# A change to a kernel

A Trainium2 kernel in raw Bass for eight cores. Each change is traced through the code before it is run; then its result is given, and at the end why.

## The inputs

From the reference program:

~~~python
kernel_name = 'mk_conv_seq_d4_conv_nchw384_r4_48164e'
~~~

The reference program's inputs, by name, type and shape, before any split over the cores:

~~~text
x: float32 [16, 96, 16, 16]
L0_conv_norm1_w: float32 [96]
L0_conv_norm2_w: float32 [96]
L0_conv_w_qkv: float32 [96, 288]
L0_conv_b_qkv: float32 [288]
L0_conv_w_proj: float32 [96, 96]
L0_conv_b_proj: float32 [96]
L0_conv_w_mlp1: float32 [96, 384]
L0_conv_b_mlp1: float32 [384]
L0_conv_w_mlp2: float32 [384, 96]
L0_conv_b_mlp2: float32 [96]
L1_conv_weight: float32 [96, 1, 3, 3]
L1_conv_bias: float32 [96]
L2_conv_W1: float32 [8, 96]
L2_conv_W2_1: float32 [8, 12]
L2_conv_W2_2: float32 [8]
L2_conv_W3: float32 [8, 96]
L2_conv_Wfc: float32 [96, 24]
L3_conv_g1: float32 [96]
L3_conv_b1: float32 [96]
L3_conv_Wc: float32 [96, 16, 3, 3]
L3_conv_g2: float32 [96]
L3_conv_b2: float32 [96]
L3_conv_w_fc1: float32 [96, 384]
L3_conv_b_fc1: float32 [384]
L3_conv_w_fc2: float32 [384, 96]
L3_conv_b_fc2: float32 [96]
~~~

## The kernel

This version passes the check below. Parts that the changes do not touch are left out, as marked.

~~~python
from contextlib import ExitStack
import numpy as np
import concourse.bass as bass
from concourse import mybir
F32 = mybir.dt.float32
F32R = mybir.dt.float32r
I32 = mybir.dt.int32
ALU = mybir.AluOpType
ACT = mybir.ActivationFunctionType
AX = mybir.AxisListType
CORES = 8
BATCH, DIM, SIDE = 16, 96, 16
IMGS = BATCH // CORES
PIX = SIDE * SIDE
HEADS, WIN, SHIFT = 8, 8, 4
HD = DIM // HEADS
WTOK = WIN * WIN
WSIDE = SIDE // WIN
NWIN = WSIDE * WSIDE
HPAIRS = HEADS // 2
DVE_KEYS, ACT_KEYS = (3, 1), (2, 3)
HROWS = 32
OUTR = HPAIRS * HROWS
HID = 4 * DIM
MT = HID // 128
GROUPS = 6
GC = DIM // GROUPS
ITERS = 25
EPS = 1e-6
LN_EPS = 1e-5
TINY = 2.0 ** -60
INV_EPS = float(np.float32(1.0) / np.float32(EPS))
RANK = 8
GROWS = 32
PAIRS = GROUPS // 2
PCH = 2 * GC
SLOTS = 4
HALF = SLOTS * GC
BLK = SIDE // 2
OUTER = BLK + 1
PADW = SIDE + 2
BCOL = BLK * BLK
OCOL = OUTER * OUTER
PIXELS = [(r, c) for r in range(2) for c in range(2)]
NEAR = [(dy, dx) for dy in range(2) for dx in range(2)]
FACTOR_GROUPS = ((0, 1), (2, 3), (4, 5))
RATIO_GROUPS = ((0, 2), (1, 3), (4, 5))
FACTOR_PLACE = {g: (c, h) for c, pair in enumerate(FACTOR_GROUPS) for h, g in enumerate(pair)}
RATIO_PLACE = {g: (c, h) for c, pair in enumerate(RATIO_GROUPS) for h, g in enumerate(pair)}
FOUR, TWO = slice(0, 2), slice(2, 3)
PARTS = (FOUR, TWO)
PART_GROUPS = ((0, 1, 2, 3), (4, 5))
SCALE = float(HD) ** -0.5
UNROLL = ((0, SHIFT, SIDE - SHIFT), (SIDE - SHIFT, 0, SHIFT))
FIX = 2.0 ** -16
BOUND = 2.0 ** 15
WMIN = 2.0 ** -14
SQRT2 = float(np.float32(np.sqrt(2.0)))
LN_EXP_SET, SIGMOID_SET, GELU_SET = 6, 2, 10
V_N1, V_N2, V_BQ, V_BK, V_BV, V_BPROJ, V_BM2, V_L1B, V_G2, V_B2, V_BF2, V_W21 = range(12)
V_L1W = 12
V_W1 = V_L1W + 9
V_W3 = V_W1 + GROWS
V_BM1 = V_W3 + GROWS
# ... lines 65 to 67 left out
V_HM = V_B1 + 1
V_PM = V_HM + GROWS
V_GS = V_PM + PAIRS
V_N = V_GS + 1
C_ID = 0
C_SLOT = C_ID + 128
C_RECROW = C_SLOT + 2 * PCH
C_RECCOL = C_RECROW + 128
C_COLMASK = C_RECCOL + 128
C_PLACE = C_COLMASK + PAIRS * GC
C_PLACEONE = C_PLACE + GC + GROUPS * PCH
C_BACK = C_PLACEONE + 3 * GC
C_HEADS = C_BACK + SLOTS * PCH
C_CENTRE = C_HEADS + HROWS
C_N = C_CENTRE + DIM
# ... lines 83 to 110 left out
def program(nc, t):
    ctx = ExitStack()
    with ctx:
        def sb(name, shape, dt=F32):
            return ctx.enter_context(nc.sbuf_tensor(name, shape, dt))
        image = [ctx.enter_context(nc.psum_tensor(f"image{j}", [128, PAIRS, 512], F32)) for j in range(IMGS)]
        bank = [image[i // PAIRS][:, i % PAIRS] for i in range(IMGS * PAIRS)]
        bank += [ctx.enter_context(nc.psum_tensor(f"sums{j}", [128, 512], F32))[:, :] for j in range(IMGS)]
        vec = sb("vec", [128, V_N])
        con = sb("con", [128, C_N])
        wrow = sb("wrow", [DIM, GC * 9])
        wqkv = sb("wqkv", [DIM, 3 * DIM])
# ... lines 123 to 134 left out
        def place(g, c):
            at = C_PLACE + GC + g * PCH - c * GC
            return con[0:DIM, at:at + PCH]
        def place_sum(c):
            at = C_PLACEONE + GC - c * GC
            return con[0:DIM, at:at + PCH]
        def back(s):
            return con[:, C_BACK + s * PCH:C_BACK + s * PCH + PCH]
        def v(col, n=1, rows=DIM):
            return vec[0:rows, col:col + n]
        xw = sb("xw", [DIM, IMGS, PIX])
        x = sb("x", [DIM, IMGS, PIX])
        xn = sb("xn", [DIM, IMGS, PIX])
        sq = sb("sq", [DIM, IMGS, PIX])
        qs = sb("qs", [DIM, IMGS, PIX])
        ks = sb("ks", [DIM, IMGS, PIX])
        kb = sb("kb", [DIM, IMGS, HEADS, PIX])
        vb = sb("vb", [128, IMGS, NWIN, OUTR])
        sx = sb("sx", [128, IMGS * 2, HEADS, WTOK])
        mx = sb("mx", [128, IMGS * 2, HEADS])
        rsum = sb("rsum", [OUTR, IMGS, PIX])
        pbias = sb("pbias", [DIM, 1])
        bk_heads = sb("bk_heads", [DIM, HEADS])
        pt = sb("pt", [128, IMGS * 2, HPAIRS, 128])
        ao = sb("ao", [OUTR, IMGS, PIX])
        hid = sb("hid", [128, IMGS, MT, PIX])
# ... lines 161 to 202 left out
        names = """ld_xw ld_x ld_vec ld_wqkv ld_wrow ld_con ld_w96 ld_w128 ld_wfc out_done mean_made vb_zero xq_zero tap w_tot
            ld_band
            a_sq a_var a_ln a_rs a_xn w_fold w_inv w_sums w_rec w_abs w_norm m1_fold
            b_qk b_kn b_qn b_v b_q b_kh b_kb b_ka b_kp b_va b_s b_mx b_sub b_exp b_pt b_pta b_ptd b_sums b_ln b_rs b_o b_ao b_pb b_pbs b_pr b_h
            c_sq c_var c_ln c_rs c_xn d_f1 d_g d_f2 d_x1 d_clip d_int d_gt d_qn d_hi d_lo diag_made
            f_c f_y f_pool g_mm g_cmb g_log g_lgs f_s
            h_c h_zc h_sq h_sq_act h_var h_ln h_rs h_g h_xm h_sum h_put h_s1 h_s1r h_nx h_init rec0 r0
# ... lines 210 to 212 left out
        S = {n: ctx.enter_context(nc.semaphore(n)) for n in names}
        block = ctx.enter_context(nc.Block())
        def tokens(w):
            return slice(w * WTOK, w * WTOK + WTOK)
        def full(a):
            return a[tuple(slice(None) for _ in a.shape)]
        def made_values(j, e):
            return bank[VAL[j]][64 * e:64 * e + 64, 0:NWIN * DIM // 2].rearrange("p (w g s) -> p w g s", w=NWIN, g=HPAIRS)
        def own_values(j, e):
            return vb[64 * e:64 * e + 64, j].rearrange("p w (g s) -> p w g s", g=HPAIRS)[:, :, :, e * HD:e * HD + HD]
        def pixels(tile, j):
            return tile[:, j].rearrange("p r c -> p (r c)")
        def half_parts(h):
            return slice(h * HALF, h * HALF + HALF)
        def parity(tile, j, row, col):
            return tile[:, j].rearrange("p (i r k c) -> p i r k c", r=2, k=BLK, c=2)[:, :, row, :, col]
        def outer(cols, dy, dx):
            return cols.rearrange("p (i k) -> p i k", i=OUTER)[:, dy:dy + BLK, dx:dx + BLK]
        def square(cols):
            return cols.rearrange("p (i k) -> p i k", i=BLK)
        def recon_of(j, chunks):
            return image[j][:, chunks, 0:OCOL]
        def corr_of(j, chunks):
            return image[j][:, chunks, 0:BCOL]
        QK, VAL, SCORE, PROB, OUT, SUMS, PROJ, WTOT = (0, 1), (2, 3), (4, 5, 6, 7), (0, 1, 2, 3), (4, 6), (5, 7), (0, 1), 6
        VAR_A, VAR_C = (6, 7), (0, 2)
        F1, F2 = ((1, 3, 4), (6, 7, 0)), (5, 6)
        TAPS, GATE, BIAS = (5, 4), 7, 5
        LN1, PUT, PUT_SUM = (3, 4), (5, 6), (7, 3)
        SUM = (6, 7)
        BACK, LN2 = (0, 3), (1, 4)
        K1, K2, FILL = ((2, 0, 6), (5, 3, 7)), (1, 4), 2
        sums = [bank[SUM[j]][:, 0:BCOL] for j in range(IMGS)]
        def sums_over(j, chunks):
            return sums[j].unsqueeze(1).to_broadcast([128, chunks.stop - chunks.start, BCOL])
        def load_functions(act, which):
            act.add_instruction(mybir.InstLoadActFuncSet(act_func_set_id=which, name=nc.get_next_instruction_name(),
                                                         engine=mybir.EngineType.Activation))
        @block.sync
        def _(sp):
            def load(dst, src):
                sp.dma_start(full(dst), full(t[src])).then_inc(S["ld_" + src], 16)
            load(xw, "xw")
            load(vec, "vec")
            sp.wait_ge(S["ld_xw"], 16)
            sp.wait_ge(S["ld_wqkv"], 16)
            sp.wait_ge(S["ld_vec"], 16)
            load(wrow, "wrow")
            load(con, "con")
            load(band, "band")
            load(w128, "w128")
            load(x, "x")
            load(w96, "w96")
            load(wfc, "wfc")
            for j in range(IMGS):
                sp.wait_ge(S["k_out"], j + 1)
                sp.dma_start(t["out"][:, j], out_t[:, j]).then_inc(S["out_done"], 16)
            sp.wait_ge(S["out_done"], 32)
        @block.gpsimd
        def _(pool):
            nc.gpsimd.memset(vb[:, :, :, :], 0.0).then_inc(S["vb_zero"], 1)
            for tile in (xq_high, xq_low):
                nc.gpsimd.memset(tile[:, :, :, :].bitcast(F32), 0.0).then_inc(S["xq_zero"], 1)
            nc.gpsimd.memset(hf[:, :, :, :], 1.0 / DIM).then_inc(S["h_init"], 1)
            pool.wait_ge(S["ld_vec"], 16)
            for j in range(IMGS):
                pool.wait_ge(S["b_kn"], j + 1)
                for h in range(DVE_KEYS[j] + ACT_KEYS[j], HEADS):
                    nc.gpsimd.tensor_scalar(kb[:, j, h, :], ks[:, j, :], v(V_BK), v(V_HM + h), ALU.add, ALU.mult).then_inc(S["b_kp"], 1)
            pool.wait_ge(S["ld_con"], 16)
            pool.wait_ge(S["w_inv"], 1)
            nc.gpsimd.tensor_scalar(wcol[:, :], col_mask, wsum[:, 1:2], 0.0, ALU.mult, ALU.add).then_inc(S["w_sums"], 1)
            nc.gpsimd.tensor_scalar(wpair[:, :], v(V_PM, PAIRS), wsum[:, 1:2], 0.0, ALU.mult, ALU.add).then_inc(S["w_sums"], 1)
            pool.wait_ge(S["w_rec"], 1)
            for c in range(PAIRS):
                pool.wait_ge(S["w_abs"], 2 * c + 2)
                w_in = band[:, 1, c].rearrange("p n o -> p (n o)")
                at = PAIRS * GC + c
                nc.gpsimd.tensor_scalar(w_in, w_in, wrec[:, at:at + 1], 0.0, ALU.mult, ALU.add).then_inc(S["w_norm"], 1)
                w_out = band[:, 0, c].rearrange("p n (s o) -> p (n s) o", o=GC)
                nc.gpsimd.tensor_tensor(w_out, w_out, wrec[:, c * GC:c * GC + GC].unsqueeze(1)
                                        .to_broadcast([128, len(NEAR) * SLOTS, GC]), ALU.mult).then_inc(S["w_norm"], 1)
            pool.wait_ge(S["h_g"], 2)
            nc.gpsimd.tensor_scalar(zx[:, 1], zx[:, 1], v(V_B1), EPS, ALU.add, ALU.max).then_inc(S["h_xm"], 1)
        @block.scalar
        def _(act):
            act.dma_start(full(wqkv), full(t["wqkv"])).then_inc(S["ld_wqkv"], 16)
            load_functions(act, LN_EXP_SET)
            def log_exp(y_out, src, bias, scale, logs, done, n):
                nc.scalar.activation(y_out, src, ACT.Ln, bias=bias).then_inc(S[logs], 1)
                act.wait_ge(S[logs], n)
                nc.scalar.activation(y_out, y_out, ACT.Exp, scale=scale).then_inc(S[done], 1)
            act.wait_ge(S["ld_vec"], 16)
            for j in range(IMGS):
                act.wait_ge(S["a_var"], j + 1)
                log_exp(sq[:, j, :], bank[VAR_A[j]][0:DIM, 0:PIX], EPS, -0.5, "a_ln", "a_rs", j + 1)
            def queries(j):
                act.wait_ge(S["b_qn"], j + 1)
                nc.scalar.activation(qs[:, j, :], qs[:, j, :], ACT.Identity, bias=v(V_BQ)).then_inc(S["b_q"], 1)
            def keys(j):
                act.wait_ge(S["b_kn"], j + 1)
                for h in range(DVE_KEYS[j], DVE_KEYS[j] + ACT_KEYS[j]):
                    nc.scalar.activation(kb[:, j, h, :], ks[:, j, :], ACT.Identity, scale=v(V_HM + h), bias=bk_heads[:, h:h + 1]
                                         ).then_inc(S["b_ka"], 1)
            act.wait_ge(S["b_kh"], 1)
            for j in range(IMGS):
                queries(j)
                keys(j)
            def exps(k):
                act.wait_ge(S["b_sub"], k + 1)
                nc.scalar.activation(sx[:, k], sx[:, k], ACT.Exp, scale=SCALE).then_inc(S["b_exp"], 1)
            def transposed(k):
                act.wait_ge(S["b_pt"], k + 1)
                nc.scalar.copy(pt[:, k].rearrange("p h n -> p (h n)"), bank[PROB[k]][:, :]).then_inc(S["b_pta"], 1)
            def values(j):
                act.wait_ge(S["b_v"], j + 1)
                for e in range(2):
                    nc.scalar.copy(own_values(j, e), made_values(j, e)).then_inc(S["b_va"], 1)
            def reciprocal_sums(j):
                act.wait_ge(S["b_sums"], j + 1)
                log_exp(rsum[:, j, :], bank[SUMS[j]][0:OUTR, 0:PIX], 0.0, -1.0, "b_ln", "b_rs", j + 1)
            exps(0)
            act.wait_ge(S["vb_zero"], 1)
            values(0)
            values(1)
            exps(1)
            transposed(0)
            exps(2)
            exps(3)
            act.wait_ge(S["w_tot"], 1)
            nc.scalar.copy(wrec[:, :], bank[WTOT][:, PIX:PIX + PAIRS * GC + PAIRS]).then_inc(S["w_rec"], 1)
            reciprocal_sums(0)
            reciprocal_sums(1)
            for j in range(IMGS):
                act.wait_ge(S["b_h"], j + 1)
                nc.scalar.square(sq[:, j, :], x[:, j, :]).then_inc(S["c_sq"], 1)
            for j in range(IMGS):
                act.wait_ge(S["c_var"], j + 1)
# ... lines 351 to 358 left out
            def high(j):
                act.wait_ge(S["d_qn"], (j + 1) * 4)
                act.wait_ge(S["xq_zero"], 2)
                nc.scalar.mul(xq_high[:, j, 1:1 + SIDE, 1:1 + SIDE], qn[:, j], FIX).then_inc(S["d_hi"], 1)
            high(0)
            high(1)
            def convolved(j):
                act.wait_ge(S["f_c"], j + 1)
                nc.scalar.activation(y[:, j], bank[TAPS[j]][0:DIM, 0:PIX], ACT.Identity,
                                     bias=l1b[:, 3:4], accum_out=pooled[:, 0, j:j + 1]).then_inc(S["f_y"], 1)
            def gated(j):
                act.wait_ge(S["g_lgs"], j + 1)
                nc.scalar.activation(zs[:, j], y[:, j], ACT.Sigmoid, bias=lgs[:, j:j + 1]
                                     ).then_inc(S["f_s"], 1)
# ... lines 373 to 402 left out
            def centred_square(h):
                act.wait_ge(S["j_c"], h + 1)
                nc.scalar.square(sq2[:, h, :], bank[LN2[h]][0:DIM, 0:PIX]).then_inc(S["j_sq"], 1)
            def log_variance(h):
                act.wait_ge(S["j_var"], h + 1)
                nc.scalar.activation(sq2[:, h, :], bank[LN2[h]][0:DIM, PIX:2 * PIX], ACT.Ln, bias=LN_EPS).then_inc(S["j_ln"], 1)
            def inverse_deviation(h):
                act.wait_ge(S["j_ln"], h + 1)
                nc.scalar.activation(sq2[:, h, :], sq2[:, h, :], ACT.Exp, scale=-0.5).then_inc(S["j_rs"], 1)
            centred_square(0)
            centred_square(1)
# ... lines 414 to 424 left out
        def _(dve):
            link_sem = ctx.enter_context(nc.semaphore("dve_link"))
            count = [0]
            def link(ins):
                count[0] += 1
                ins.then_inc(link_sem, 1)
                dve.wait_ge(link_sem, count[0])
            nc.vector.memset(mean_mat, 1.0 / DIM).then_inc(S["mean_made"], 1)
            dve.wait_ge(S["ld_xw"], 16)
            for j in range(IMGS):
                nc.vector.tensor_tensor(sq[:, j, :], xw[:, j, :], xw[:, j, :], ALU.mult).then_inc(S["a_sq"], 1)
            dve.wait_ge(S["ld_vec"], 16)
            dve.wait_ge(S["ld_wqkv"], 16)
            nc.vector.tensor_scalar(wqkv[:, :], wqkv[:, :], v(V_N1), None, ALU.mult).then_inc(S["w_fold"], 1)
            dve.wait_ge(S["ld_wrow"], 16)
            link(nc.vector.scalar_tensor_tensor(out=wabs[:, :], in0=wrow[:, :], scalar=-1.0, in1=wrow[:, :], op0=ALU.mult, op1=ALU.max))
            link(nc.vector.tensor_reduce(wsum[:, 0:1], wabs[:, :], AX.X, ALU.add))
            link(nc.vector.tensor_scalar(wsum[:, 0:1], wsum[:, 0:1], EPS, None, ALU.max))
            nc.vector.reciprocal(wsum[:, 1:2], wsum[:, 0:1]).then_inc(S["w_inv"], 1)
            nc.vector.tensor_scalar(bk_heads[:, :], v(V_HM, HEADS), v(V_BK), None, ALU.mult).then_inc(S["b_kh"], 1)
            def scaled(j):
                dve.wait_ge(S["a_rs"], j + 1)
                dve.wait_ge(S["b_qk"], j + 1)
                for tile, at, done in ((ks, PIX, "b_kn"), (qs, 0, "b_qn")):
                    nc.vector.tensor_tensor(tile[:, j, :], bank[QK[j]][0:DIM, at:at + PIX], sq[:, j, :], ALU.mult).then_inc(S[done], 1)
            def keys(j):
                dve.wait_ge(S["b_kn"], j + 1)
                for h in range(DVE_KEYS[j]):
                    ins = nc.vector.tensor_scalar(kb[:, j, h, :], ks[:, j, :], v(V_BK), v(V_HM + h), ALU.add, ALU.mult)
                ins.then_inc(S["b_kb"], 1)
            def for_values(j):
                nc.vector.tensor_tensor(xn[:, j, :], xw[:, j, :], sq[:, j, :], ALU.mult).then_inc(S["a_xn"], 1)
            scaled(0)
            keys(0)
            for_values(0)
            scaled(1)
            keys(1)
            for_values(1)
            def maxima(k):
                s3 = bank[SCORE[k]][:, :].rearrange("p (h n) -> p h n", h=HEADS)
                dve.wait_ge(S["b_s"], k + 1)
                nc.vector.tensor_reduce(mx[:, k, :], s3, AX.X, ALU.max).then_inc(S["b_mx"], 1)
                dve.wait_ge(S["b_mx"], k + 1)
                nc.vector.tensor_tensor(sx[:, k], s3, mx[:, k, :].unsqueeze(2).to_broadcast([128, HEADS, WTOK]),
                                        ALU.subtract).then_inc(S["b_sub"], 1)
            maxima(0)
            maxima(1)
            maxima(2)
            maxima(3)
            def transposed(k):
                dve.wait_ge(S["b_pt"], k + 1)
                nc.vector.tensor_copy(pt[:, k].rearrange("p h n -> p (h n)"), bank[PROB[k]][:, :]).then_inc(S["b_ptd"], 1)
            transposed(1)
            transposed(2)
            transposed(3)
            def absolute_weights(c, m):
                w = band[:, m, c].rearrange("p n o -> p (n o)").bitcast(I32)
                nc.vector.tensor_scalar(w, w, 0x7FFFFFFF, None, ALU.bitwise_and).then_inc(S["w_abs"], 1)
            def after(n):
                dve.wait_ge(S["tap"], n)
            def over_sums(j):
                dve.wait_ge(S["b_o"], j + 1)
                dve.wait_ge(S["b_rs"], j + 1)
                nc.vector.tensor_tensor(ao[:, j, :], bank[OUT[j]][0:OUTR, 0:PIX], rsum[:, j, :], ALU.mult).then_inc(S["b_ao"], 1)
            def attention_residual(j):
                dve.wait_ge(S["b_pr"], j + 1)
                nc.vector.scalar_tensor_tensor(out=x[:, j, :], in0=bank[PROJ[j]][0:DIM, 0:PIX], scalar=pbias[:, :],
                                               in1=x[:, j, :], op0=ALU.add, op1=ALU.add).then_inc(S["b_h"], 1)
            w9, absw, man, pw, up, sg = vec[0:DIM, V_L1W:V_L1W + 9], *(l1w[:, k, :] for k in range(5))
            nc.vector.scalar_tensor_tensor(out=absw, in0=w9, scalar=-1.0, in1=w9, op0=ALU.mult, op1=ALU.max).then_inc(S["tap"], 1)
            nc.vector.tensor_scalar(man, w9, 0.0, None, ALU.is_gt).then_inc(S["tap"], 1)
            nc.vector.tensor_scalar(sg, w9, 0.0, None, ALU.is_lt).then_inc(S["tap"], 1)
            dve.wait_ge(S["ld_band"], 16)
            absolute_weights(0, 1)
            after(3)
            nc.vector.tensor_scalar(absw, absw, WMIN, 1.0, ALU.max, ALU.min).then_inc(S["tap"], 1)
            nc.vector.tensor_tensor(sg, man, sg, ALU.subtract).then_inc(S["tap"], 1)
            absolute_weights(0, 0)
            after(5)
            nc.vector.tensor_scalar(l1i[:, 0, :], absw.bitcast(I32), 0x7FFFFF, 0x3F800000, ALU.bitwise_and, ALU.bitwise_or).then_inc(S["tap"], 1)
            nc.vector.tensor_scalar(l1i[:, 1, :], absw.bitcast(I32), 0x7F800000, None, ALU.bitwise_and).then_inc(S["tap"], 1)
            absolute_weights(1, 1)
            after(7)
            nc.vector.tensor_scalar(up, l1i[:, 0, :].bitcast(F32), SQRT2, 1.0, ALU.is_gt, ALU.add).then_inc(S["tap"], 1)
            dve.wait_ge(S["b_pb"], 1)
            nc.vector.tensor_tensor(pbias[:, :], bank[PROJ[0]][0:DIM, PIX:PIX + 1], v(V_BPROJ), ALU.add).then_inc(S["b_pbs"], 1)
            over_sums(0)
            after(8)
# ... lines 513 to 515 left out
            dve.wait_ge(S["ld_x"], 16)
            dve.wait_ge(S["b_pbs"], 1)
            attention_residual(0)
            after(9)
            nc.vector.tensor_tensor(pw, pw, sg, ALU.mult).then_inc(S["tap"], 1)
            attention_residual(1)
            dve.wait_ge(S["ld_w96"], 16)
            nc.vector.tensor_scalar(wm1, wm1, v(V_N2), None, ALU.mult).then_inc(S["m1_fold"], 1)
            dve.wait_ge(S["k_bias"], 1)
            nc.vector.tensor_tensor(bf1[:, :], bank[BIAS][:, 0:MT], v(V_BF1, MT, 128), ALU.add).then_inc(S["k_bf"], 1)
            absolute_weights(2, 1)
            absolute_weights(2, 0)
# ... lines 528 to 533 left out
            def diagonal(k):
                return nc.vector.tensor_scalar(diag[:, k, :], con[0:DIM, C_ID:C_ID + DIM], pw[:, k:k + 1], None, ALU.mult)
# ... lines 536 to 550 left out
            def residual(j):
                dve.wait_ge(S["d_f2"], j + 1)
                nc.vector.scalar_tensor_tensor(out=x1[:, j, :], in0=bank[F2[j]][0:DIM, 0:PIX], scalar=v(V_BM2), in1=x[:, j, :],
                                               op0=ALU.add, op1=ALU.add).then_inc(S["d_x1"], 1)
            def clip(j):
                dve.wait_ge(S["d_x1"], j + 1)
                nc.vector.tensor_scalar(x1[:, j, :], x1[:, j, :], -BOUND, BOUND - 1, ALU.max, ALU.min).then_inc(S["d_clip"], 1)
            def to_int(j):
                dve.wait_ge(S["d_clip"], j + 1)
                nc.vector.tensor_scalar(qi[:, j, :], x1[:, j, :], 1.0 / FIX, None, ALU.mult).then_inc(S["d_int"], 1)
# ... lines 561 to 587 left out
            def first_reciprocal(c):
                dve.wait_ge(S["rec0"], 1)
                nc.vector.reciprocal(r0[:, c], image[0][:, c, 0:OCOL]).then_inc(S["r0"], 1)
# ... lines 591 to 594 left out
            def combined(j):
                dve.wait_ge(S["g_mm"], j + 1)
                nc.vector.tensor_scalar(cmb[:, j:j + 1], bank[GATE][0:3 * GROWS, j:j + 1], v(V_GS), None, ALU.mult).then_inc(S["g_cmb"], 1)
            def logits(j):
                dve.wait_ge(S["g_log"], j + 1)
                nc.vector.tensor_copy(lgs[:, j:j + 1], bank[GATE][0:DIM, 8 + j:9 + j]).then_inc(S["g_lgs"], 1)
# ... lines 601 to 630 left out
            def tagged(j, part):
                return PARTS[part], ("four", "two")[part] + str(j)
# ... lines 633 to 699 left out
            for j in range(IMGS):
                dve.wait_ge(S["j_back"], j + 1)
                nc.vector.tensor_tensor(z2[:, j], bank[BACK[j]][0:DIM, 0:PIX], zs[:, j], ALU.add).then_inc(S["j_z2"], 1)
            for h in range(IMGS):
                dve.wait_ge(S["j_rs"], h + 1)
                nc.vector.tensor_tensor(yn[:, h, :], bank[LN2[h]][0:DIM, 0:PIX], sq2[:, h, :], ALU.mult).then_inc(S["j_yn"], 1)
            for h in range(2):
                dve.wait_ge(S["j_c"], h + 1)
                nc.vector.tensor_scalar(z2[:, h, :], z2[:, h, :], v(V_BF2), None, ALU.add).then_inc(S["j_zb"], 1)
            for h in range(2):
                dve.wait_ge(S["k_f2"], h + 1)
                dve.wait_ge(S["j_zb"], h + 1)
                nc.vector.tensor_tensor(out_t[:, h, :], bank[K2[h]][0:DIM, 0:PIX], z2[:, h, :], ALU.add).then_inc(S["k_out"], 1)
        @block.tensor
        def _(pe):
            def keep_busy(products, b, at=0):
                zeros = nc.const_aps.tensor(0.0, [128, 128], F32)
                for _ in range(products):
                    nc.tensor.matmul(bank[b][0:32, at:at + 128], zeros[:, 0:32], zeros, start=True, stop=True)
            keep_busy(9, 4)
            pe.wait_ge(S["mean_made"], 1)
            def mean_square(j):
                pe.wait_ge(S["a_sq"], j + 1)
                nc.tensor.matmul(bank[VAR_A[j]][0:DIM, 0:PIX], mean_mat, sq[:, j, :], start=True, stop=True).then_inc(S["a_var"], 1)
            def project(j):
                if j == 0:
                    pe.wait_ge(S["w_fold"], 1)
                xf = xw[:, j, :]
                nc.tensor.matmul(bank[QK[j]][0:DIM, PIX:2 * PIX], wqkv[:, DIM:2 * DIM], xf, start=True, stop=True)
                nc.tensor.matmul(bank[QK[j]][0:DIM, 0:PIX], wqkv[:, 0:DIM], xf, start=True, stop=True).then_inc(S["b_qk"], 1)
            def project_values(j):
                pe.wait_ge(S["a_xn"], j + 1)
                wv = wqkv[:, 2 * DIM:3 * DIM].rearrange("p (g e s) -> p g e s", g=HPAIRS, e=2)
                for w in range(NWIN):
                    for e in range(2):
                        at = w * DIM // 2
                        mm = nc.tensor.matmul(bank[VAL[j]][64 * e:64 * e + 64, at:at + DIM // 2], xn[:, j, tokens(w)], wv[:, :, e, :],
                                              start=True, stop=True)
                mm.then_inc(S["b_v"], 1)
            def scores(k):
                j, p = divmod(k, 2)
                pe.wait_ge(S["b_q"], j + 1)
                pe.wait_ge(S["b_kb"], j + 1)
                pe.wait_ge(S["b_ka"], sum(ACT_KEYS[0:j + 1]))
                pe.wait_ge(S["b_kp"], sum(HEADS - a - b for a, b in zip(DVE_KEYS[0:j + 1], ACT_KEYS)))
                for n in range(2):
                    w = 2 * p + n
                    mm = nc.tensor.matmul(bank[SCORE[k]][64 * n:64 * n + 64, :], qs[:, j, tokens(w)], kb[:, j, :, tokens(w)],
                                          start=True, stop=True)
                mm.then_inc(S["b_s"], 1)
            def transpose(k):
                pe.wait_ge(S["b_exp"], k + 1)
                probs = sx[:, k].rearrange("p h n -> p (h n)")
                for hp in range(HPAIRS):
                    mm = nc.tensor.transpose(bank[PROB[k]][:, hp * 128:hp * 128 + 128], probs[:, hp * 128:hp * 128 + 128], ident)
                mm.then_inc(S["b_pt"], 1)
            def attend_sums(k):
                j, p = divmod(k, 2)
                if k == 0:
                    pe.wait_ge(S["b_pta"], 1)
                else:
                    pe.wait_ge(S["b_ptd"], k)
                out = bank[SUMS[j]][:, 0:PIX].rearrange("p (u r z c) -> p u z r c", u=WSIDE, r=WIN, z=WSIDE)
                for hp in range(HPAIRS):
                    rows = slice(hp * HROWS, hp * HROWS + HROWS)
                    mm = nc.tensor.matmul(out[rows, p], head_ones, pt[:, k, hp, :].rearrange("p (z r c) -> p z r c", z=WSIDE, r=WIN),
                                          start=True, stop=True)
                if p:
                    mm.then_inc(S["b_sums"], 1)
            def attend_values(k):
                j, p = divmod(k, 2)
                out = bank[OUT[j]][:, 0:PIX].rearrange("p (u r z c) -> p u z r c", u=WSIDE, r=WIN, z=WSIDE)
                for n in range(2):
                    for hp in range(HPAIRS):
                        rows = slice(hp * HROWS, hp * HROWS + HROWS)
                        mm = nc.tensor.matmul(out[rows, p, n], vb[:, j, 2 * p + n, rows],
                                              pt[:, k, hp, n * WTOK:n * WTOK + WTOK].rearrange("p (r c) -> p r c", r=WIN),
                                              start=True, stop=True)
                if p:
                    mm.then_inc(S["b_o"], 1)
            def project_out(j):
                pe.wait_ge(S["b_ao"], j + 1)
                nc.tensor.matmul(bank[PROJ[j]][0:DIM, 0:PIX], wproj, ao[:, j, :], start=True, stop=True).then_inc(S["b_pr"], 1)
            for j in range(IMGS):
                mean_square(j)
                project(j)
            keep_busy(9, 4)
            scores(0)
            scores(1)
            project_values(0)
            project_values(1)
            scores(2)
            scores(3)
            pe.wait_ge(S["ld_con"], 16)
            transpose(0)
            transpose(1)
            pe.wait_ge(S["b_va"], 2 * IMGS)
            attend_sums(0)
            attend_values(0)
            transpose(2)
            pe.wait_ge(S["w_sums"], 2)
            at = PIX + PAIRS * GC
            nc.tensor.matmul(bank[WTOT][:, PIX:at], rec_col, wcol[:, :], start=True, stop=True)
            nc.tensor.matmul(bank[WTOT][:, at:at + PAIRS], rec_row, wpair[:, :], start=True, stop=True).then_inc(S["w_tot"], 1)
            transpose(3)
            attend_sums(1)
            attend_values(1)
            pe.wait_ge(S["ld_w128"], 16)
            nc.tensor.matmul(bank[PROJ[0]][0:DIM, PIX:PIX + 1], wproj, v(V_BV, 1, OUTR), start=True, stop=True).then_inc(S["b_pb"], 1)
            pe.wait_ge(S["w_rec"], 1)
            attend_sums(2)
# ... lines 811 to 820 left out
            for j in range(IMGS):
                pe.wait_ge(S["c_sq"], j + 1)
                nc.tensor.matmul(bank[VAR_C[j]][0:DIM, 0:PIX], mean_mat, sq[:, j, :], start=True, stop=True).then_inc(S["c_var"], 1)
                keep_busy((0, 4)[j], SCORE[3])
            pe.wait_ge(S["m1_fold"], 1)
            def expand(j, m):
                nc.tensor.matmul(bank[F1[j][m]][:, 0:PIX], wm1[:, m * 128:m * 128 + 128], xn[:, j, :],
                                 start=True, stop=True).then_inc(S["d_f1"], 1)
            def contract(j, m):
                pe.wait_ge(S["d_g"], j * MT + m + 1)
                return nc.tensor.matmul(bank[F2[j]][0:DIM, 0:PIX], wm2[:, m, :], hid[:, j, m, :], start=(m == 0), stop=(m == MT - 1))
# ... lines 832 to 844 left out
            mm.then_inc(S["d_f2"], 1)
            def reconstruction(j, part, taken=None):
                for n, (dy, dx) in enumerate(NEAR):
                    for k, g in enumerate(PART_GROUPS[part]):
# ... lines 849 to 896 left out
            def cleared(b, n):
                nc.tensor.matmul(bank[b][:, 0:n], zeros, con[:, 0:n], start=True, stop=True)
# ... lines 899 to 905 left out
            def gate_logits(j):
                pe.wait_ge(S["g_cmb"], j + 1)
                nc.tensor.matmul(bank[GATE][0:DIM, 8 + j:9 + j], wfc[:, :], cmb[:, j:j + 1], start=True, stop=True).then_inc(S["g_log"], 1)
            def centred(j):
                pe.wait_ge(S["f_s"], j + 1)
                nc.tensor.matmul(bank[LN1[j]][0:DIM, 0:PIX], centre_mat, zs[:, j], start=True, stop=True).then_inc(S["h_c"], 1)
            def variance(j):
                pe.wait_ge(S[("h_sq_act", "h_sq")[j]], 1)
                nc.tensor.matmul(bank[LN1[j]][0:DIM, PIX:2 * PIX], mean_mat, zq[:, j], start=True, stop=True).then_inc(S["h_var"], 1)
# ... lines 915 to 975 left out
            def sums_of_image_1():
                factor_sums(1, 1, True, False)
                factor_sums(1, 0, False, True)
# ... lines 979 to 1001 left out
            def centred_sum(h):
                pe.wait_ge(S["j_z2"], h + 1)
                nc.tensor.matmul(bank[LN2[h]][0:DIM, 0:PIX], centre_mat, z2[:, h, :], start=True, stop=True).then_inc(S["j_c"], 1)
            def squares_mean(h):
                pe.wait_ge(S["j_sq"], h + 1)
                nc.tensor.matmul(bank[LN2[h]][0:DIM, PIX:2 * PIX], mean_mat, sq2[:, h, :], start=True, stop=True).then_inc(S["j_var"], 1)
            def widen(h, m):
                nc.tensor.matmul(bank[K1[h][m]][:, 0:PIX], wf1[:, m * 128:m * 128 + 128], yn[:, h, :], start=True, stop=True
                                 ).then_inc(S["k_f1"], 1)
            def narrow(h, m):
                pe.wait_ge(S["k_g"], h * MT + m + 1)
                return nc.tensor.matmul(bank[K2[h]][0:DIM, 0:PIX], wf2[:, m, :], hid2[:, h, m, :], start=(m == 0), stop=(m == MT - 1))
# ... lines 1014 to 1038 left out
def core_arrays(a):
    vec, con = shape_constants()
    def col(c, arr):
        arr = np.asarray(arr)
        arr = arr.reshape(arr.shape[0], -1)
        vec[0:arr.shape[0], c:c + arr.shape[1]] = arr
    def head_rows(arr):
        rows = np.zeros((HPAIRS, HROWS, arr.shape[1]), np.float32)
        rows[:, 0:2 * HD] = arr.reshape(HPAIRS, 2 * HD, arr.shape[1])
        return rows.reshape(OUTR, arr.shape[1])
    bqkv = a["L0_conv_b_qkv"]
    for c, arr in ((V_N1, a["L0_conv_norm1_w"]), (V_N2, a["L0_conv_norm2_w"]), (V_BQ, bqkv[0:DIM]), (V_BK, bqkv[DIM:2 * DIM]),
                   (V_BV, head_rows(bqkv[2 * DIM:, None])), (V_BPROJ, a["L0_conv_b_proj"]), (V_BM2, a["L0_conv_b_mlp2"]),
                   (V_L1B, a["L1_conv_bias"]), (V_G1, a["L3_conv_g1"]), (V_B1, a["L3_conv_b1"]),
                   (V_G2, a["L3_conv_g2"]), (V_B2, a["L3_conv_b2"]), (V_BF2, a["L3_conv_b_fc2"]),
# ... lines 1054 to 1078 left out
def kernel(**inputs):
# ... lines 1080 to 1088 left out
    for core in range(CORES):
# ... lines 1090 to 1094 left out
    t = {k[3:]: nc.dram_tensor(k, val.shape, mybir.dt.from_np(val.dtype), kind="ExternalInput").ap()
         for k, val in maps[0].items()}
    t["out"] = nc.dram_tensor("out_0", (DIM, IMGS, PIX), F32, kind="ExternalOutput").ap()
# ... lines 1098 to 1100 left out
    return np.ascontiguousarray(np.concatenate(each, axis=0))
~~~

## The check

Each version is built for the chip and then run in the instruction-level simulator with its race detector on. The run must end, and the outputs must be finite and agree with the reference within bounds. A version can fail by a data race, a semaphore race, a deadlock, NaN or inf, wrong values, a read of memory that it has not written, or a refusal by the build. The simulator fills memory that was never written with NaN and refuses most reads of bytes that still belong to an earlier tile. The race detector takes semaphore waits and drains, with what follows from them, as order. Queue order serves between TensorE's matmuls and transposes, except in the row-tile case below; on another engine it does not order a compute instruction's write after an earlier compute instruction's read, whatever the distance. It also counts as data races, when nothing orders them, two engines on one PSUM bank and 32-partition quadrant, reads included; two matmuls from different row tiles of one tiling mode into one bank and quadrant; and two Pool instructions in which different Q7 cores both read or both write the same 16 partitions, the cores being counted from each operand's start partition. A wait on an engine's compute instruction covers its earlier compute instructions. Most reads of SBUF or PSUM bytes last written under another tensor's name are refused, padding included.

## Change 1, to the kernel above

~~~diff
--- before.py
+++ after.py
@@ -18,7 +18,7 @@
 WSIDE = SIDE // WIN
 NWIN = WSIDE * WSIDE
 HPAIRS = HEADS // 2
-DVE_KEYS, ACT_KEYS = (3, 1), (2, 3)
+QUARTER = HEADS // 2
 HROWS = 32
 OUTR = HPAIRS * HROWS
 HID = 4 * DIM
@@ -57,8 +57,9 @@
 WMIN = 2.0 ** -14
 SQRT2 = float(np.float32(np.sqrt(2.0)))
 LN_EXP_SET, SIGMOID_SET, GELU_SET = 6, 2, 10
-V_N1, V_N2, V_BQ, V_BK, V_BV, V_BPROJ, V_BM2, V_L1B, V_G2, V_B2, V_BF2, V_W21 = range(12)
-V_L1W = 12
+V_N1, V_N2, V_BV, V_BPROJ, V_BM2, V_L1B, V_G2, V_B2, V_BF2, V_W21 = range(10)
+V_BQ, V_BK = 10, 12
+V_L1W = 14
 V_W1 = V_L1W + 9
 V_W3 = V_W1 + GROWS
 V_BM1 = V_W3 + GROWS
@@ -113,9 +114,9 @@
     with ctx:
         def sb(name, shape, dt=F32):
             return ctx.enter_context(nc.sbuf_tensor(name, shape, dt))
-        image = [ctx.enter_context(nc.psum_tensor(f"image{j}", [128, PAIRS, 512], F32)) for j in range(IMGS)]
-        bank = [image[i // PAIRS][:, i % PAIRS] for i in range(IMGS * PAIRS)]
-        bank += [ctx.enter_context(nc.psum_tensor(f"sums{j}", [128, 512], F32))[:, :] for j in range(IMGS)]
+        psum = ctx.enter_context(nc.psum_tensor("psum", [128, 8, 512], F32))
+        bank = [psum[:, i] for i in range(8)]
+        image = [psum[:, j * PAIRS:j * PAIRS + PAIRS] for j in range(IMGS)]
         vec = sb("vec", [128, V_N])
         con = sb("con", [128, C_N])
         wrow = sb("wrow", [DIM, GC * 9])
@@ -146,15 +147,13 @@
         x = sb("x", [DIM, IMGS, PIX])
         xn = sb("xn", [DIM, IMGS, PIX])
         sq = sb("sq", [DIM, IMGS, PIX])
-        qs = sb("qs", [DIM, IMGS, PIX])
-        ks = sb("ks", [DIM, IMGS, PIX])
-        kb = sb("kb", [DIM, IMGS, HEADS, PIX])
+        wqk = sb("wqk", [DIM, 2 * HEADS, HROWS])
+        qk = sb("qk", [128, IMGS, 4, PIX])
         vb = sb("vb", [128, IMGS, NWIN, OUTR])
         sx = sb("sx", [128, IMGS * 2, HEADS, WTOK])
         mx = sb("mx", [128, IMGS * 2, HEADS])
         rsum = sb("rsum", [OUTR, IMGS, PIX])
         pbias = sb("pbias", [DIM, 1])
-        bk_heads = sb("bk_heads", [DIM, HEADS])
         pt = sb("pt", [128, IMGS * 2, HPAIRS, 128])
         ao = sb("ao", [OUTR, IMGS, PIX])
         hid = sb("hid", [128, IMGS, MT, PIX])
@@ -203,7 +202,7 @@
         names = """ld_xw ld_x ld_vec ld_wqkv ld_wrow ld_con ld_w96 ld_w128 ld_wfc out_done mean_made vb_zero xq_zero tap w_tot
             ld_band
             a_sq a_var a_ln a_rs a_xn w_fold w_inv w_sums w_rec w_abs w_norm m1_fold
-            b_qk b_kn b_qn b_v b_q b_kh b_kb b_ka b_kp b_va b_s b_mx b_sub b_exp b_pt b_pta b_ptd b_sums b_ln b_rs b_o b_ao b_pb b_pbs b_pr b_h
+            wqk_zero wv_fold b_qk b_qkd b_qka b_v b_vd b_va b_s b_mx b_sub b_exp b_pt b_pta b_ptd b_sums b_ln b_rs b_o b_ao b_pb b_pbs b_pr b_h
             c_sq c_var c_ln c_rs c_xn d_f1 d_g d_f2 d_x1 d_clip d_int d_gt d_qn d_hi d_lo diag_made
             f_c f_y f_pool g_mm g_cmb g_log g_lgs f_s
             h_c h_zc h_sq h_sq_act h_var h_ln h_rs h_g h_xm h_sum h_put h_s1 h_s1r h_nx h_init rec0 r0
@@ -234,8 +233,9 @@
             return image[j][:, chunks, 0:OCOL]
         def corr_of(j, chunks):
             return image[j][:, chunks, 0:BCOL]
-        QK, VAL, SCORE, PROB, OUT, SUMS, PROJ, WTOT = (0, 1), (2, 3), (4, 5, 6, 7), (0, 1, 2, 3), (4, 6), (5, 7), (0, 1), 6
-        VAR_A, VAR_C = (6, 7), (0, 2)
+        QK, VAL, SCORE, PROB, OUT, SUMS, PROJ, WTOT = ((4, 5, 6, 7), (5, 6, 7, 4)), (4, 5), (0, 4), (0, 1, 2, 3), (4, 6), (5, 7), (0, 1), 6
+        VAR_A, VAR_C = (0, 1), (0, 2)
+        PARTS_OF_QK = (2, 0, 3, 1)
         F1, F2 = ((1, 3, 4), (6, 7, 0)), (5, 6)
         TAPS, GATE, BIAS = (5, 4), 7, 5
         LN1, PUT, PUT_SUM = (3, 4), (5, 6), (7, 3)
@@ -270,15 +270,12 @@
             sp.wait_ge(S["out_done"], 32)
         @block.gpsimd
         def _(pool):
+            nc.gpsimd.memset(wqk[:, :, :], 0.0).then_inc(S["wqk_zero"], 1)
             nc.gpsimd.memset(vb[:, :, :, :], 0.0).then_inc(S["vb_zero"], 1)
             for tile in (xq_high, xq_low):
                 nc.gpsimd.memset(tile[:, :, :, :].bitcast(F32), 0.0).then_inc(S["xq_zero"], 1)
             nc.gpsimd.memset(hf[:, :, :, :], 1.0 / DIM).then_inc(S["h_init"], 1)
             pool.wait_ge(S["ld_vec"], 16)
-            for j in range(IMGS):
-                pool.wait_ge(S["b_kn"], j + 1)
-                for h in range(DVE_KEYS[j] + ACT_KEYS[j], HEADS):
-                    nc.gpsimd.tensor_scalar(kb[:, j, h, :], ks[:, j, :], v(V_BK), v(V_HM + h), ALU.add, ALU.mult).then_inc(S["b_kp"], 1)
             pool.wait_ge(S["ld_con"], 16)
             pool.wait_ge(S["w_inv"], 1)
             nc.gpsimd.tensor_scalar(wcol[:, :], col_mask, wsum[:, 1:2], 0.0, ALU.mult, ALU.add).then_inc(S["w_sums"], 1)
@@ -306,37 +303,34 @@
             for j in range(IMGS):
                 act.wait_ge(S["a_var"], j + 1)
                 log_exp(sq[:, j, :], bank[VAR_A[j]][0:DIM, 0:PIX], EPS, -0.5, "a_ln", "a_rs", j + 1)
-            def queries(j):
-                act.wait_ge(S["b_qn"], j + 1)
-                nc.scalar.activation(qs[:, j, :], qs[:, j, :], ACT.Identity, bias=v(V_BQ)).then_inc(S["b_q"], 1)
-            def keys(j):
-                act.wait_ge(S["b_kn"], j + 1)
-                for h in range(DVE_KEYS[j], DVE_KEYS[j] + ACT_KEYS[j]):
-                    nc.scalar.activation(kb[:, j, h, :], ks[:, j, :], ACT.Identity, scale=v(V_HM + h), bias=bk_heads[:, h:h + 1]
-                                         ).then_inc(S["b_ka"], 1)
-            act.wait_ge(S["b_kh"], 1)
-            for j in range(IMGS):
-                queries(j)
-                keys(j)
+            def heads_copy(j, n):
+                act.wait_ge(S["b_qk"], 4 * j + n + 1)
+                part = PARTS_OF_QK[n]
+                bias = (V_BQ, V_BK)[part // 2] + part % 2
+                nc.scalar.activation(qk[:, j, part], bank[QK[j][n]][:, 0:PIX], ACT.Identity, bias=v(bias, 1, 128)).then_inc(S["b_qka"], 1)
             def exps(k):
                 act.wait_ge(S["b_sub"], k + 1)
                 nc.scalar.activation(sx[:, k], sx[:, k], ACT.Exp, scale=SCALE).then_inc(S["b_exp"], 1)
             def transposed(k):
                 act.wait_ge(S["b_pt"], k + 1)
                 nc.scalar.copy(pt[:, k].rearrange("p h n -> p (h n)"), bank[PROB[k]][:, :]).then_inc(S["b_pta"], 1)
-            def values(j):
-                act.wait_ge(S["b_v"], j + 1)
+            def values_of_image_1():
+                act.wait_ge(S["vb_zero"], 1)
+                act.wait_ge(S["b_v"], 2)
                 for e in range(2):
-                    nc.scalar.copy(own_values(j, e), made_values(j, e)).then_inc(S["b_va"], 1)
+                    nc.scalar.copy(own_values(1, e), made_values(1, e)).then_inc(S["b_va"], 1)
             def reciprocal_sums(j):
                 act.wait_ge(S["b_sums"], j + 1)
                 log_exp(rsum[:, j, :], bank[SUMS[j]][0:OUTR, 0:PIX], 0.0, -1.0, "b_ln", "b_rs", j + 1)
+            heads_copy(0, 0)
+            heads_copy(0, 2)
+            for n in range(4):
+                heads_copy(1, n)
+            values_of_image_1()
             exps(0)
-            act.wait_ge(S["vb_zero"], 1)
-            values(0)
-            values(1)
             exps(1)
             transposed(0)
+            transposed(1)
             exps(2)
             exps(3)
             act.wait_ge(S["w_tot"], 1)
@@ -435,38 +429,40 @@
                 nc.vector.tensor_tensor(sq[:, j, :], xw[:, j, :], xw[:, j, :], ALU.mult).then_inc(S["a_sq"], 1)
             dve.wait_ge(S["ld_vec"], 16)
             dve.wait_ge(S["ld_wqkv"], 16)
-            nc.vector.tensor_scalar(wqkv[:, :], wqkv[:, :], v(V_N1), None, ALU.mult).then_inc(S["w_fold"], 1)
+            dve.wait_ge(S["wqk_zero"], 1)
+            nc.vector.tensor_scalar(wqk[:, :, 0:HD], wqkv[:, 0:2 * DIM].rearrange("p (h s) -> p h s", h=2 * HEADS), v(V_N1), None, ALU.mult
+                                    ).then_inc(S["w_fold"], 1)
+            nc.vector.tensor_scalar(wqkv[:, 2 * DIM:3 * DIM], wqkv[:, 2 * DIM:3 * DIM], v(V_N1), None, ALU.mult).then_inc(S["wv_fold"], 1)
+            def normalised(j):
+                dve.wait_ge(S["a_rs"], j + 1)
+                nc.vector.tensor_tensor(xn[:, j, :], xw[:, j, :], sq[:, j, :], ALU.mult).then_inc(S["a_xn"], 1)
+            def heads_copy(n):
+                dve.wait_ge(S["b_qk"], n + 1)
+                part = PARTS_OF_QK[n]
+                bias = (V_BQ, V_BK)[part // 2] + part % 2
+                nc.vector.tensor_scalar(qk[:, 0, part], bank[QK[0][n]][:, 0:PIX], v(bias, 1, 128), None, ALU.add).then_inc(S["b_qkd"], 1)
+            normalised(0)
+            normalised(1)
             dve.wait_ge(S["ld_wrow"], 16)
             link(nc.vector.scalar_tensor_tensor(out=wabs[:, :], in0=wrow[:, :], scalar=-1.0, in1=wrow[:, :], op0=ALU.mult, op1=ALU.max))
             link(nc.vector.tensor_reduce(wsum[:, 0:1], wabs[:, :], AX.X, ALU.add))
             link(nc.vector.tensor_scalar(wsum[:, 0:1], wsum[:, 0:1], EPS, None, ALU.max))
             nc.vector.reciprocal(wsum[:, 1:2], wsum[:, 0:1]).then_inc(S["w_inv"], 1)
-            nc.vector.tensor_scalar(bk_heads[:, :], v(V_HM, HEADS), v(V_BK), None, ALU.mult).then_inc(S["b_kh"], 1)
-            def scaled(j):
-                dve.wait_ge(S["a_rs"], j + 1)
-                dve.wait_ge(S["b_qk"], j + 1)
-                for tile, at, done in ((ks, PIX, "b_kn"), (qs, 0, "b_qn")):
-                    nc.vector.tensor_tensor(tile[:, j, :], bank[QK[j]][0:DIM, at:at + PIX], sq[:, j, :], ALU.mult).then_inc(S[done], 1)
-            def keys(j):
-                dve.wait_ge(S["b_kn"], j + 1)
-                for h in range(DVE_KEYS[j]):
-                    ins = nc.vector.tensor_scalar(kb[:, j, h, :], ks[:, j, :], v(V_BK), v(V_HM + h), ALU.add, ALU.mult)
-                ins.then_inc(S["b_kb"], 1)
-            def for_values(j):
-                nc.vector.tensor_tensor(xn[:, j, :], xw[:, j, :], sq[:, j, :], ALU.mult).then_inc(S["a_xn"], 1)
-            scaled(0)
-            keys(0)
-            for_values(0)
-            scaled(1)
-            keys(1)
-            for_values(1)
+            heads_copy(1)
+            heads_copy(3)
+            dve.wait_ge(S["vb_zero"], 1)
+            dve.wait_ge(S["b_v"], 1)
+            for e in range(2):
+                nc.vector.tensor_copy(own_values(0, e), made_values(0, e)).then_inc(S["b_vd"], 1)
             def maxima(k):
-                s3 = bank[SCORE[k]][:, :].rearrange("p (h n) -> p h n", h=HEADS)
-                dve.wait_ge(S["b_s"], k + 1)
-                nc.vector.tensor_reduce(mx[:, k, :], s3, AX.X, ALU.max).then_inc(S["b_mx"], 1)
+                j, p = divmod(k, 2)
+                s4 = psum[:, SCORE[j]:SCORE[j] + QUARTER, p * 128:p * 128 + 128].rearrange("p g (e n) -> p g e n", e=2)
+                m4 = mx[:, k, :].rearrange("p (g e) -> p g e", e=2)
+                dve.wait_ge(S["b_s"], j + 1)
+                nc.vector.tensor_reduce(m4, s4, AX.X, ALU.max).then_inc(S["b_mx"], 1)
                 dve.wait_ge(S["b_mx"], k + 1)
-                nc.vector.tensor_tensor(sx[:, k], s3, mx[:, k, :].unsqueeze(2).to_broadcast([128, HEADS, WTOK]),
-                                        ALU.subtract).then_inc(S["b_sub"], 1)
+                nc.vector.tensor_tensor(sx[:, k].rearrange("p (g e) n -> p g e n", e=2), s4,
+                                        m4.unsqueeze(3).to_broadcast([128, QUARTER, 2, WTOK]), ALU.subtract).then_inc(S["b_sub"], 1)
             maxima(0)
             maxima(1)
             maxima(2)
@@ -474,9 +470,7 @@
             def transposed(k):
                 dve.wait_ge(S["b_pt"], k + 1)
                 nc.vector.tensor_copy(pt[:, k].rearrange("p h n -> p (h n)"), bank[PROB[k]][:, :]).then_inc(S["b_ptd"], 1)
-            transposed(1)
             transposed(2)
-            transposed(3)
             def absolute_weights(c, m):
                 w = band[:, m, c].rearrange("p n o -> p (n o)").bitcast(I32)
                 nc.vector.tensor_scalar(w, w, 0x7FFFFFFF, None, ALU.bitwise_and).then_inc(S["w_abs"], 1)
@@ -496,6 +490,7 @@
             nc.vector.tensor_scalar(sg, w9, 0.0, None, ALU.is_lt).then_inc(S["tap"], 1)
             dve.wait_ge(S["ld_band"], 16)
             absolute_weights(0, 1)
+            transposed(3)
             after(3)
             nc.vector.tensor_scalar(absw, absw, WMIN, 1.0, ALU.max, ALU.min).then_inc(S["tap"], 1)
             nc.vector.tensor_tensor(sg, man, sg, ALU.subtract).then_inc(S["tap"], 1)
@@ -721,32 +716,27 @@
             def mean_square(j):
                 pe.wait_ge(S["a_sq"], j + 1)
                 nc.tensor.matmul(bank[VAR_A[j]][0:DIM, 0:PIX], mean_mat, sq[:, j, :], start=True, stop=True).then_inc(S["a_var"], 1)
-            def project(j):
-                if j == 0:
-                    pe.wait_ge(S["w_fold"], 1)
-                xf = xw[:, j, :]
-                nc.tensor.matmul(bank[QK[j]][0:DIM, PIX:2 * PIX], wqkv[:, DIM:2 * DIM], xf, start=True, stop=True)
-                nc.tensor.matmul(bank[QK[j]][0:DIM, 0:PIX], wqkv[:, 0:DIM], xf, start=True, stop=True).then_inc(S["b_qk"], 1)
+            def project(j, n):
+                part = PARTS_OF_QK[n]
+                heads = wqk[:, part * QUARTER:part * QUARTER + QUARTER].rearrange("p h s -> p (h s)")
+                nc.tensor.matmul(bank[QK[j][n]][:, 0:PIX], heads, xn[:, j, :], start=True, stop=True).then_inc(S["b_qk"], 1)
             def project_values(j):
-                pe.wait_ge(S["a_xn"], j + 1)
-                wv = wqkv[:, 2 * DIM:3 * DIM].rearrange("p (g e s) -> p g e s", g=HPAIRS, e=2)
+                wv = wqkv[:, 2 * DIM:3 * DIM].rearrange("p (e g s) -> p g e s", g=HPAIRS, e=2)
                 for w in range(NWIN):
                     for e in range(2):
                         at = w * DIM // 2
                         mm = nc.tensor.matmul(bank[VAL[j]][64 * e:64 * e + 64, at:at + DIM // 2], xn[:, j, tokens(w)], wv[:, :, e, :],
                                               start=True, stop=True)
                 mm.then_inc(S["b_v"], 1)
-            def scores(k):
-                j, p = divmod(k, 2)
-                pe.wait_ge(S["b_q"], j + 1)
-                pe.wait_ge(S["b_kb"], j + 1)
-                pe.wait_ge(S["b_ka"], sum(ACT_KEYS[0:j + 1]))
-                pe.wait_ge(S["b_kp"], sum(HEADS - a - b for a, b in zip(DVE_KEYS[0:j + 1], ACT_KEYS)))
-                for n in range(2):
-                    w = 2 * p + n
-                    mm = nc.tensor.matmul(bank[SCORE[k]][64 * n:64 * n + 64, :], qs[:, j, tokens(w)], kb[:, j, :, tokens(w)],
-                                          start=True, stop=True)
-                mm.then_inc(S["b_s"], 1)
+            def scores(j, e):
+                for p in range(2):
+                    for n in range(2):
+                        for g in range(QUARTER):
+                            rows, w = slice(g * HROWS, g * HROWS + HROWS), 2 * p + n
+                            at = p * 128 + e * WTOK
+                            mm = nc.tensor.matmul(bank[SCORE[j] + g][64 * n:64 * n + 64, at:at + WTOK], qk[rows, j, e, tokens(w)],
+                                                  qk[rows, j, 2 + e, tokens(w)], start=True, stop=True, skip_group_check=True)
+                return mm
             def transpose(k):
                 pe.wait_ge(S["b_exp"], k + 1)
                 probs = sx[:, k].rearrange("p h n -> p (h n)")
@@ -755,10 +745,10 @@
                 mm.then_inc(S["b_pt"], 1)
             def attend_sums(k):
                 j, p = divmod(k, 2)
-                if k == 0:
-                    pe.wait_ge(S["b_pta"], 1)
+                if k < 2:
+                    pe.wait_ge(S["b_pta"], k + 1)
                 else:
-                    pe.wait_ge(S["b_ptd"], k)
+                    pe.wait_ge(S["b_ptd"], k - 1)
                 out = bank[SUMS[j]][:, 0:PIX].rearrange("p (u r z c) -> p u z r c", u=WSIDE, r=WIN, z=WSIDE)
                 for hp in range(HPAIRS):
                     rows = slice(hp * HROWS, hp * HROWS + HROWS)
@@ -780,28 +770,47 @@
             def project_out(j):
                 pe.wait_ge(S["b_ao"], j + 1)
                 nc.tensor.matmul(bank[PROJ[j]][0:DIM, 0:PIX], wproj, ao[:, j, :], start=True, stop=True).then_inc(S["b_pr"], 1)
-            for j in range(IMGS):
-                mean_square(j)
-                project(j)
-            keep_busy(9, 4)
-            scores(0)
-            scores(1)
+            mean_square(0)
+            mean_square(1)
+            pe.wait_ge(S["w_fold"], 1)
+            pe.wait_ge(S["a_xn"], 1)
+            for n in range(4):
+                project(0, n)
+            pe.wait_ge(S["wv_fold"], 1)
+            pe.wait_ge(S["b_qka"], 1)
             project_values(0)
+            pe.wait_ge(S["b_qkd"], 1)
+            scores(0, 0)
+            pe.wait_ge(S["a_xn"], 2)
+            project(1, 0)
+            pe.wait_ge(S["b_qka"], 2)
+            pe.wait_ge(S["b_qkd"], 2)
+            scores(0, 1).then_inc(S["b_s"], 1)
+            project(1, 1)
+            project(1, 2)
+            pe.wait_ge(S["b_vd"], 2)
+            project(1, 3)
+            pe.wait_ge(S["b_qka"], 3)
             project_values(1)
-            scores(2)
-            scores(3)
+            pe.wait_ge(S["b_qka"], 4)
+            keep_busy(4, QK[1][1])
+            pe.wait_ge(S["b_qka"], 6)
+            pe.wait_ge(S["b_va"], 2)
+            scores(1, 0)
+            scores(1, 1).then_inc(S["b_s"], 1)
             pe.wait_ge(S["ld_con"], 16)
+            pe.wait_ge(S["b_sub"], 2)
             transpose(0)
             transpose(1)
-            pe.wait_ge(S["b_va"], 2 * IMGS)
+            transpose(2)
+            pe.wait_ge(S["b_sub"], 2 * IMGS)
             attend_sums(0)
             attend_values(0)
-            transpose(2)
+            transpose(3)
             pe.wait_ge(S["w_sums"], 2)
             at = PIX + PAIRS * GC
             nc.tensor.matmul(bank[WTOT][:, PIX:at], rec_col, wcol[:, :], start=True, stop=True)
             nc.tensor.matmul(bank[WTOT][:, at:at + PAIRS], rec_row, wpair[:, :], start=True, stop=True).then_inc(S["w_tot"], 1)
-            transpose(3)
             attend_sums(1)
             attend_values(1)
             pe.wait_ge(S["ld_w128"], 16)
@@ -821,7 +830,7 @@
             for j in range(IMGS):
                 pe.wait_ge(S["c_sq"], j + 1)
                 nc.tensor.matmul(bank[VAR_C[j]][0:DIM, 0:PIX], mean_mat, sq[:, j, :], start=True, stop=True).then_inc(S["c_var"], 1)
-                keep_busy((0, 4)[j], SCORE[3])
+                keep_busy((0, 4)[j], 7)
             pe.wait_ge(S["m1_fold"], 1)
             def expand(j, m):
                 nc.tensor.matmul(bank[F1[j][m]][:, 0:PIX], wm1[:, m * 128:m * 128 + 128], xn[:, j, :],
@@ -1044,10 +1053,14 @@
         vec[0:arr.shape[0], c:c + arr.shape[1]] = arr
     def head_rows(arr):
         rows = np.zeros((HPAIRS, HROWS, arr.shape[1]), np.float32)
-        rows[:, 0:2 * HD] = arr.reshape(HPAIRS, 2 * HD, arr.shape[1])
+        rows[:, 0:2 * HD] = arr.reshape(2, HPAIRS, HD, arr.shape[1]).transpose(1, 0, 2, 3).reshape(HPAIRS, 2 * HD, arr.shape[1])
         return rows.reshape(OUTR, arr.shape[1])
+    def quarters(arr):
+        rows = np.zeros((2, QUARTER, HROWS), np.float32)
+        rows[:, :, 0:HD] = arr.reshape(2, QUARTER, HD)
+        return rows.reshape(2, 128).T
     bqkv = a["L0_conv_b_qkv"]
-    for c, arr in ((V_N1, a["L0_conv_norm1_w"]), (V_N2, a["L0_conv_norm2_w"]), (V_BQ, bqkv[0:DIM]), (V_BK, bqkv[DIM:2 * DIM]),
+    for c, arr in ((V_N1, a["L0_conv_norm1_w"]), (V_N2, a["L0_conv_norm2_w"]), (V_BQ, quarters(bqkv[0:DIM])), (V_BK, quarters(bqkv[DIM:2 * DIM])),
                    (V_BV, head_rows(bqkv[2 * DIM:, None])), (V_BPROJ, a["L0_conv_b_proj"]), (V_BM2, a["L0_conv_b_mlp2"]),
                    (V_L1B, a["L1_conv_bias"]), (V_G1, a["L3_conv_g1"]), (V_B1, a["L3_conv_b1"]),
                    (V_G2, a["L3_conv_g2"]), (V_B2, a["L3_conv_b2"]), (V_BF2, a["L3_conv_b_fc2"]),
~~~

### Trace

1. The diff in order.
 - `DVE_KEYS, ACT_KEYS` go; `QUARTER = 4` arrives.
 - `vec` columns are renumbered: `V_BQ, V_BK = 10, 12`, `V_L1W = 14`.
 - `image0/1` and `sums0/1` become one tensor `psum`, with `bank` and `image` as views.
 - `qs`, `ks`, `kb`, `bk_heads` go; `wqk` and `qk` arrive.
 - Semaphores: seven go; `wqk_zero wv_fold b_qkd b_qka b_vd` arrive.
 - Bank maps: QK, VAL (4,5), SCORE (0,4), VAR_A (0,1), `PARTS_OF_QK`.
 - Pool: memset of `wqk` added, key products removed.
 - ACT: `heads_copy`, values of image 1, `transposed(1)`.
 - DVE: two folds, `normalised`, `heads_copy`, values of image 0, 4-D maxima, `transposed(2)` and `(3)`.
 - PE: per-part projections, row-tiled scores, new waits; `keep_busy` bank 7.
 - Host: head order (e g s), `quarters`.

2. Columns and space. `range(10)` meets ten names. `V_BQ` takes 10 and 11, `V_BK` 12 and 13, and `V_L1W` is 14, so nothing overlaps. `quarters` gives (128, 2), zero in the padded rows, and `col` writes 128 rows. SBUF falls: `kb` (16 KiB) and `qs`/`ks` (4 KiB) leave, `qk` (8 KiB) and `wqk` (2 KiB) enter. PSUM held 3+3+1+1 = 8 banks before and holds 8 now. Semaphores fall by two.

3. Is `wqk` fully written before PE reads it? Pool zeros it; DVE waits `wqk_zero` and writes `[:, :, 0:HD]` from 192 columns as 16 heads of 12, incrementing `w_fold`. PE waits `w_fold`. The heads slice is 4×32 = 128 columns, so `project` fills all 128 output partitions, pad rows with zeros. `wv_fold` touches columns 192 to 287 only, apart from what the first fold reads.

4. Normalisation. `normalised(j)` waits `a_rs >= j+1`, which follows ACT's Exp into `sq`; `a_xn` then releases PE. The old path scaled q and k after the product; normalising the column first is the same arithmetic, and both biases are still added afterwards.

5. PE, image 0, by hand. Projections 0..3 write banks 4, 5, 6, 7 with parts 2, 0, 3, 1.
 - `project_values(0)` rewrites bank 4: is ACT's read over? `b_qka >= 1` is `heads_copy(0, 0)`, that reader.
 - `scores(0, 0)` needs parts 0 and 2: part 2 comes with `b_qka` 1, part 0 with `b_qkd` 1. It writes banks 0..3, where ACT's Ln read the variance in 0 and 1; those ACT instructions precede the one counted by `b_qka`.
 - `project(1, 0)` writes bank 5, read by DVE's `heads_copy(1)`, covered by `b_qkd >= 1`.
 - `scores(0, 1)` needs parts 1 and 3: `b_qka >= 2` and `b_qkd >= 2`.

6. PE, image 1. Projections 1 and 2 write banks 6 and 7, whose readers are covered by those waits. `project(1, 3)` writes bank 4 after `b_vd >= 2`, the two DVE value copies. `project_values(1)` writes bank 5 after `b_qka >= 3`, the copy of `project(1, 0)`. `keep_busy(4, 6)` follows `b_qka >= 4`, the reader of bank 6. `scores(1, ·)` writes banks 4..7 after `b_qka >= 6` (all ACT copies) and `b_va >= 2` (bank 5 values).

7. Can ACT and DVE read one bank together? ACT's first bank-5 read needs `b_qk >= 5`, issued behind `b_qkd >= 1`. ACT's bank-7 read needs `b_qk >= 7`, behind `b_qkd >= 2`. ACT's bank-4 read at `b_qk >= 8` lies behind `b_vd >= 2`. Each pair has an ordering wait.

8. Row tiles. In `scores`, K = 32 at partition 32g is row tile g, and it goes to `bank[SCORE[j] + g]`. The Trainium skill's PSUM page warns that different row tiles writing one bank and quadrant collide. Here g = 0..3 go to four banks, so every score write to a bank comes from one row tile. The writes there by `project` (K = 96), `keep_busy` and the transposes (K = 128) use the full row mode. Base partitions 0, 32, 64, 96 and column starts 0 and 64 are positions the TensorE page names.

9. Does `start=True` destroy earlier scores? Each matmul writes distinct columns `p*128 + e*64` and halves `64n`, and nothing accumulates. The PSUM page says `first_mm` clears bits, not data. Harmless.

10. Maxima. `s4` for k = 0 is banks 0..3, columns 0..127, as (g, e, n) = (4, 2, 64), three free dims. `m4` matches `mx[:, k]` with h = 2g+e, and `b_mx` waits before the subtract reads it. The subtract has one PSUM tensor input; the other, `m4`, is in SBUF. For k = 3 it is banks 4..7, columns 128..255, after `b_s >= 2`.

11. Transposes into banks 0..3. Could `transpose(0)` overwrite image 0 scores still read by `maxima(1)`? `pe.wait_ge(S["b_sub"], 2)` closes that. `attend_sums(0)` on bank 5 and `attend_values(0)` on bank 4 follow `b_sub >= 4`, after the last score read; WTOT in bank 6 lies further on.

12. Copies of `pt`. ACT makes k = 0, 1 (`b_pta` 1, 2); DVE makes k = 2, 3 (`b_ptd` 1, 2). `attend_sums` asks `k + 1` and `k - 1`: 1, 2, 1, 2. These also order the readers of banks 0 and 1 before PROJ uses them.

13. Deadlock over the new order? ACT does the image 1 values before `exps(0)`: these need `b_v` 2, hence `b_vd` 2, which DVE gives before maxima. ACT's `transposed(0)` and `(1)` need `b_exp` 1, 2 and `b_sub` 2, all earlier. `exps(2)` needs `b_sub` 3, from scores already issued; then `transpose(2)`, DVE `transposed(2)`, `transpose(3)`, DVE `transposed(3)`. Pool's `w_sums` needs `w_inv`, earlier on DVE and behind only `a_rs` and loads. No cycle.

14. Head order. Part 0 holds q heads 0..3, part 1 heads 4..7, so (g, e) is head 4e+g. Values use `(e g s)`, and `vb` row `g*32 + e*12 + s` holds head 4e+g. `head_rows` transposes to (g, e, s), which gives V_BV that order. `wproj` is built in left-out lines of `core_arrays`; they are not guessed at. Transposed probabilities keep e in partition halves, as `made_values` does.

15. `vb` is zeroed before DVE and ACT write it, by their `vb_zero` waits; PE reads after `b_vd` 2 and `b_va` 2. The two images' slices are disjoint. Bias columns on ACT and DVE follow `ld_vec`.

16. Weighing: no printed step leaves a fault. The riskiest access is the row-tiled scores over banks 4..7 just after projections and value copies; `b_qka >= 6`, `b_va >= 2` and the earlier `b_vd >= 2` close it, and one bank per g closes the tile collision. Left-out users of `bank`, `image` and `wproj` are the remaining uncertainty. The forecast is a pass.

Verdict before the run: it passes the check (chance of passing: 86 in 100).

### Result

The version passed the check.

## Why change 1 passed

A near version failed with a data race:

~~~text
PsumBankConflict: PSUM bank conflict (core 0): PE WRITE(psum) and the earlier Activation READ(psum) both use PSUM bank 6, partitions 0-31, and nothing orders them: the earlier instruction is Activation instruction #9 and engine PE is only synchronized with Activation instructions through #8.
Prior Instruction I-113 : ACT Activation wait:S[b_qk]>=6 out=[dt.float32@qk_set+1024:[[2048, 128], [1, 256]]] in=[dt.float32@psum_set+3072:[[4096, 128], [1, 256]], dt.float32@vec_set+10:[[131, 128], [1, 1]], 1, 0] func=ActivationFunctionType.Identity  update:S[b_qka]++1
[cut]
~~~

From that version to this one:

~~~diff
--- before.py
+++ after.py
@@ -793,5 +793,6 @@
             pe.wait_ge(S["b_qka"], 3)
             project_values(1)
-            keep_busy(4, SCORE[1] + 2)
+            pe.wait_ge(S["b_qka"], 4)
+            keep_busy(4, QK[1][1])
             pe.wait_ge(S["b_qka"], 6)
             pe.wait_ge(S["b_va"], 2)
~~~

The place where the near version broke is PE's filler before the image 1 scores. `keep_busy(4, QK[1][1])` writes zeros into partitions 0-31 of bank 6, since QK[1] is `(5, 6, 7, 4)`. Bank 6 also holds `project(1, 1)`, which ACT's `heads_copy(1, 1)` reads after `b_qk` 6.

ACT's copies count on `b_qka` as 1, 2 for image 0 and 3 to 6 for image 1, so that reader raises it to 4. `pe.wait_ge(S["b_qka"], 4)` puts the filler behind it.

The near version lacked this wait and had only `pe.wait_ge(S["b_qka"], 3)`. Its `SCORE[1] + 2` is also 6, so the changed bank expression moves nothing. The message names the pair: Activation reading `psum_set+3072` (6 × 512) with `wait:S[b_qk]>=6`, and PE synchronized through Activation #8 when the reader is #9. The later wait for 6 stands after the filler and cannot help it.

The deciding rule, from the check and the message, is that two engines on one bank and quadrant need an order. The PSUM page says such a collision raises an error on the chip; the near version on a chip is not run.

The scores that follow stand behind `b_qka` 6 and `b_va` 2, with one bank per row tile.

The trace in hindsight. Step 6 decided it: "`keep_busy(4, 6)` follows `b_qka >= 4`, the reader of bank 6" is the line that the near version lacked. Step 16 ranked the scores above that filler, but its waits are right.

Step 13 is false in "behind only `a_rs` and loads": before `w_inv`, DVE also waits `wqk_zero`, which Pool's first instruction gives, and `link_sem`, which DVE's own instructions raise. No cycle follows.

Step 14 left `wproj` open, since its lines in `core_arrays` are not printed; step 16 left the unseen users of `bank` and `image` open. The pass settles both in the simulator.

To carry over. When filler matmuls are placed in a bank that still holds another engine's input, count that reader's semaphore increment and check that a PE wait for that count, or a wait or drain from which that reader's completion follows, stands before the filler, not after it.
